# Graph layer with edge filters, per-edge attention over heads and bucketed aggregation

A Trainium2 kernel in raw Bass, and a series of changes to it. Each change is traced through the code, then its result is given.

`prep` sorts 212500 edges into 98 buckets of 128 nodes, and writes edge records and key, value and query tables to DRAM. `edges` walks 928 units of 256 edges in 116 turns of `DEPTH` = 8. The sync queue loads records and gpsimd gathers table rows; vector builds one-hot selectors and multiplies, tensor transposes selectors, expands queries and sums into the four banks of `ag_ps`, and scalar evacuates, scales and exponentiates. Many stages run a fixed number of units ahead through `ahead` or behind through `behind`; semaphores, most of them counting units, order the buffer slots. `keep` copies finished buckets into `aggr`, and `finish` projects them and adds the base rows.

## The inputs

The reference program's inputs, by name, type and shape:

~~~text
x: float32 [12500, 256]
src: int32 [212500]
dst: int32 [212500]
edge_attr_64: float32 [212500, 64]
edge_weight: float32 [212500]
L0_gnn_w1: float32 [64, 256]
L0_gnn_b1: float32 [256]
L0_gnn_w2: float32 [256, 256]
L0_gnn_b2: float32 [256]
L0_gnn_ln_w: float32 [256]
L0_gnn_ln_b: float32 [256]
L0_gnn_wq: float32 [256, 256]
L0_gnn_bq: float32 [256]
L0_gnn_wk: float32 [256, 256]
L0_gnn_bk: float32 [256]
L0_gnn_wv: float32 [256, 256]
L0_gnn_bv: float32 [256]
L0_gnn_wo: float32 [256, 256]
L0_gnn_bo: float32 [256]
L0_gnn_gate: float32 [1]
~~~

## The kernel

This version passes the check below. Parts that the changes do not touch are left out, as marked.

~~~python
from contextlib import ExitStack
import concourse.bass as bass
from concourse import mybir
F32 = mybir.dt.float32
BF16 = mybir.dt.bfloat16
I16 = mybir.dt.int16
I32 = mybir.dt.int32
ALU = mybir.AluOpType
ACT = mybir.ActivationFunctionType
AX_X = mybir.AxisListType.X
P = 128
N = 12500
E = 212500
H = 256
NH, HD = 8, 32
NRBF = 64
EPS = 1e-5
BUCKETS = -(-N // P)
NPAD = BUCKETS * P
LAST_ROWS = N - (BUCKETS - 1) * P
SHIFT = 7
COLS = E // P
TAIL = E - COLS * P
GC = 8
GROUPS = -(-(COLS + 1) // GC)
CPAD = GROUPS * GC
BODY = 16
BODIES = GROUPS // BODY
LASTG = GROUPS - 1
LASTC = COLS - LASTG * GC
RING = 4
NOBUCKET = 200
CHUNKS = ((0, 1), (1, 3), (3, 7), (7, 11), (11, 13))
TMAX = 512
RB = 16
QB = 4
IDS = BUCKETS + 2
VBUCKETS = 62
PAIR_SHIFT = 12
PAIR = 1 << PAIR_SHIFT
NB = 9
BATCHES = -(-BUCKETS // NB)
LASTB = BUCKETS - (BATCHES - 1) * NB
TILE_SLOTS = (3, 4, 6, 7, 9, 10, 12, 13, 14)
QUERY_SLOTS = ((5, 1), (8, 0), (8, 1), (11, 0), (11, 1), (15, 1), (16, 1), (17, 1), (18, 1))
UNIT = 2 * P
USHIFT = 8
DEPTH = 8
UNITS = -(-((E + BUCKETS * (UNIT - 1)) // UNIT) // DEPTH) * DEPTH
SLOTS = UNITS * UNIT
FULL = E // UNIT
REC = H + 4
R_CUT, R_DST, R_LOC = H, H + 1, H + 2
TAB = 3 * H
ZROWS = 16
ZPIECES = UNIT // ZROWS
KVDEPTH = 4
MDEPTH = 4
LAG = 3
QLAG = 1
BANKS = 4
NG = 7
NGROUPS = BUCKETS // NG
QC = 7
QCHUNKS = BUCKETS // QC
QAHEAD = 4
def build(nc, x, src, dst, rbf, weight, w1, b1, w2, b2, ln_w, ln_b, wq, bq, wk, bk, wv, bv, wo, bo, gate, out):
    recs = nc.dram_tensor("records", [SLOTS, REC], F32).ap()
    table = nc.dram_tensor("kvx_table", [NPAD, TAB], F32).ap()
    queries = nc.dram_tensor("query_table", [NPAD, H], F32).ap()
    base = nc.dram_tensor("x_plus_h", [NPAD, H], F32).ap()
    with ExitStack() as ctx:
        def sb(name, shape, dt, stack=ctx):
            return stack.enter_context(nc.sbuf_tensor(name, shape, dt))
        def sem(name):
            return ctx.enter_context(nc.semaphore(name))
# ... lines 77 to 85 left out
def prep(nc, sem, x, src, dst, rbf, weight, w1, b1, w2, b2, ln_w, ln_b, wq, bq, wk, bk, wv, bv, wo, bo,
         gate, recs, table, queries, base, ident, iota1, wos, unit_bucket):
    with ExitStack() as st:
        def sb(name, shape, dt=F32):
            return st.enter_context(nc.sbuf_tensor(name, shape, dt))
        def ps(name, shape, dt=F32):
            return st.enter_context(nc.psum_tensor(name, shape, dt))
# ... lines 93 to 185 left out
        NPAR = 16 * 17
        SEGMENTS = ((0, 1), (1, 2), (2, 3), (3, 7), (7, 9), (9, 10), (10, 11), (11, 12), (12, 13))
# ... lines 188 to 194 left out
        def tiles_of(batch):
            return LASTB if batch == BATCHES - 1 else NB
        def query_tiles(lo, k, late):
            now = [(1, t) for t, slot in enumerate(QUERY_SLOTS) if slot == (k, late) and 1 <= lo <= BATCHES and t < tiles_of(lo - 1)]
            held = [(2, t) for t, slot in enumerate(QUERY_SLOTS) if slot == (k + BODY, late) and 2 <= lo <= BATCHES + 1 and t < tiles_of(lo - 2)]
            return held + now
        block = st.enter_context(nc.Block())
        @block.sync
        def _(sp):
            sp.wait_ge(s["filled"], 3)
            for to, of, loaded in ((src_i, src, "src_loaded"), (dst_i, dst, "edges_loaded"), (wgt, weight, "edges_loaded")):
                sp.dma_start(to[:, 0:COLS], of[0:COLS * P].rearrange("(p t) -> p t", p=P)).then_inc(s[loaded], 16)
                sp.dma_start(to[0:TAIL, COLS:COLS + 1], of[COLS * P:E].rearrange("(p t) -> p t", t=1)).then_inc(s[loaded], 16)
            for to, of in ((w1d[0:NRBF, :], w1), (w1d[NRBF:P, :], w1),
                           (w2s[:], w2.rearrange("(c p) n -> p c n", p=P)), (wos[:], wo.rearrange("(c p) n -> p c n", p=P)),
                           (wqs[:], wq.rearrange("(c p) n -> p c n", p=P)),
                           (wkvs[:, :, 0:H], wk.rearrange("(c p) n -> p c n", p=P)),
                           (wkvs[:, :, H:2 * H], wv.rearrange("(c p) n -> p c n", p=P)),
                           (lnw_b[:], ln_w.partition_broadcast(P)), (lnb_b[:], ln_b.partition_broadcast(P)),
                           (b2b[:], b2.partition_broadcast(P)), (gate_b[:], gate.partition_broadcast(P)),
                           (b1t[:, 0:1], b1[0:P].rearrange("(p a) -> p a", a=1)), (b1t[:, 1:2], b1[P:H].rearrange("(p a) -> p a", a=1)),
                           (bq_b[:], bq.partition_broadcast(P)), (bkv_b[:, 0:H], bk.partition_broadcast(P)),
                           (bkv_b[:, H:2 * H], bv.partition_broadcast(P)), (bo_b[:], bo.partition_broadcast(P))):
                sp.dma_start(to, of).then_inc(s["params_loaded"], 16)
            sp.wait_ge(s["consts"], 2)
            sp.dma_start(recs[FULL * UNIT:, :].rearrange("(u n s) f -> u n (s f)", n=ZPIECES, s=ZROWS),
                         zero[0:UNITS - FULL, :].unsqueeze(1).to_broadcast([UNITS - FULL, ZPIECES, ZROWS * REC])).then_inc(s["zeros_stored"], 16)
            def load(g, q, turned):
                if turned is not None:
                    sp.wait_ge(s["rbf_turned"], turned)
                of = rbf_v[:, g * GC:(g + 1) * GC, :] if isinstance(g, int) else rbf_v[:, bass.ds(g * GC, GC), :]
                sp.dma_start(rbf_in[:, q].rearrange("p (c f) -> p c f", c=GC), of).then_inc(rbf_loaded[q], 16)
            sp.wait_ge(s["filled"], 4)
            for q in range(RING):
                load(q, q, None)
            with sp.Fori(1, GROUPS // RING - 1) as i:
                for q in range(RING):
                    load(i * RING + q, q, i * RING + q - RING + 1)
            for q in range(RING - 1):
                load(LASTG - RING + 1 + q, q, LASTG - 2 * RING + 2 + q)
            sp.wait_ge(s["rbf_turned"], LASTG - RING + 1)
            last_in = rbf_in[:, RING - 1].rearrange("p (c f) -> p c f", c=GC)
            sp.dma_start(last_in[:, 0:LASTC, :], rbf_v[:, LASTG * GC:COLS, :]).then_inc(rbf_loaded[RING - 1], 16)
            sp.dma_start(last_in[0:TAIL, LASTC, :], rbf[COLS * P:E, :]).then_inc(rbf_loaded[RING - 1], 16)
# ... lines 239 to 270 left out
            def power(i, lo, h):
                n = tiles_of(lo)
                pool.wait_ge(s["ve_done"], i * 2 + h + 1)
                pool.tensor_tensor(r0[:, h, 0:n], ve[:, h, 0:n], mhalf[:, 0:n], ALU.pow).then_inc(s["pow_done"], 1)
# ... lines 275 to 286 left out
            def body(i, lo):
                for k in range(BODY):
                    if lo < BATCHES and k in (2, 10):
                        power(i, lo, (2, 10).index(k))
                    scatter(i * BODY + k, k)
# ... lines 292 to 296 left out
        def _(dve):
            steps = [0]
            def link(ins):
                steps[0] += 1
                ins.then_inc(s["v"], 1)
                dve.wait_ge(s["v"], steps[0])
# ... lines 303 to 316 left out
            def tally(m, q):
                dve.scalar_tensor_tensor(equal[:, q * CPAD:(q + 1) * CPAD], pair, ids[:, bass.ds(m, 1)], worth, ALU.is_equal, ALU.mult,
                                         accum_out=both[:, bass.ds(m, 1)]).then_inc(s["tallied"], 1)
# ... lines 320 to 335 left out
            link(dve.tensor_tensor(count[:, VBUCKETS:], above[:, VBUCKETS:BUCKETS], above[:, VBUCKETS + 1:], ALU.subtract))
            dve.tensor_scalar(count[:, VBUCKETS:], count[:, VBUCKETS:], 0.5, None, ALU.mult).then_inc(s["tallied"], 1)
            dve.wait_ge(s["totals"], 1)
            link(dve.tensor_scalar(units_i[:], kv_ps[:, 0:BUCKETS], 1.0, float(UNIT - 1), ALU.max, ALU.add))
# ... lines 340 to 345 left out
            link(dve.tensor_copy(fill_f[:], kv_ps[:, 0:BUCKETS]))
            dve.scalar_tensor_tensor(fill_f[:], units_f[:], float(UNIT), fill_f[:], ALU.mult, ALU.add).then_inc(s["filled_to"], 1)
            dve.wait_ge(s["ends_turned"], 1)
            link(dve.tensor_copy(end_col[:], cs_ps[0:BUCKETS, 0:1]))
# ... lines 350 to 357 left out
            def compare(b, m, chunk, nth):
                lo, hi = CHUNKS[chunk]
                if m == 0 and not (isinstance(nth, int) and nth == 0):
                    dve.wait_ge(s["settled"], nth)
                c0, T = lo * BODY * GC, (hi - lo) * BODY * GC
                dve.tensor_scalar(eq[:, m, 0:T], bucket[:, c0:c0 + T], ids[:, bass.ds(b, 1)], None, ALU.is_equal).then_inc(s["compared"], 1)
            def count_up(b, m, chunk, nth):
                lo, hi = CHUNKS[chunk]
                T = (hi - lo) * BODY * GC
                dve.wait_ge(s["compared"], nth + 1)
                if not (isinstance(nth, int) and nth == 0):
                    dve.wait_ge(s["settled"], nth)
                dve.tensor_tensor_scan(cs_ps[:, 0:T], eq[:, m, 0:T], eq[:, m, 0:T], run[:, bass.ds(b, 1)], ALU.add, ALU.max).then_inc(s["scanned"], 1)
            def settle(b, m, chunk, nth):
                lo, hi = CHUNKS[chunk]
# ... lines 373 to 375 left out
                dve.copy_predicated(pos[:, c0:c0 + T], eq[:, m, 0:T].bitcast(I16), cs_ps[:, 0:T])
                dve.tensor_copy(run[:, bass.ds(b, 1)], cs_ps[:, T - 1:T]).then_inc(s["settled"], 1)
            def row_equal(n):
                if n > 1:
# ... lines 380 to 383 left out
            def row_pick(n):
                if n > 1:
                    dve.wait_ge(s["row_summed"], n - 1)
                for c in range(RB // QB):
                    dve.wait_ge(s["row_ranked"], n * (RB // QB) + c + 1)
                    of = rank_ps[c][:, 0:QB * BUCKETS].rearrange("p (r b) -> p r b", r=QB)
                    dve.tensor_tensor(prod[:, n % 2, c * QB:(c + 1) * QB], eqT[:, n % 2, c * QB:(c + 1) * QB], of, ALU.mult).then_inc(s["row_prod"], 1)
            def row_sum(n):
                dve.wait_ge(s["row_prod"], (n + 1) * (RB // QB))
                dve.tensor_reduce(posT[:, n * RB:(n + 1) * RB], prod[:, n % 2], AX_X, ALU.add).then_inc(s["row_summed"], 1)
            BLOCKS = P // RB
# ... lines 395 to 399 left out
            link(dve.tensor_scalar(src_i, src_i, P - 1, None, ALU.bitwise_and))
            dve.tensor_scalar(meta[:, :, 2], src_i, 1.0, 1.0, ALU.mult, ALU.add).then_inc(s["meta_ready"], 1)
            dve.wait_ge(s["edges_loaded"], 16 * 4)
            dve.tensor_scalar(meta[:, :, 1], dst_i, 1.0, 1.0, ALU.mult, ALU.add).then_inc(s["meta_ready"], 1)
            for n in range(BLOCKS):
                row_pick(n)
# ... lines 406 to 412 left out
            HU = UNITS // 2
# ... lines 414 to 416 left out
            dve.memset(unit_bucket[:, 0:LAG + 1], 0)
            dve.memset(unit_bucket[:, LAG + 1 + UNITS:], 0).then_inc(s["unit_ready"], 1)
            dve.wait_ge(s["params_loaded"], NPAR)
            def statistics(of, i, lo, h, a, b):
# ... lines 421 to 432 left out
            def normaliser(i, lo, h):
                n = tiles_of(lo)
                c = (i * 2 + h) * 5
                dve.wait_ge(s["pow_done"], i * 2 + h + 1)
                dve.tensor_tensor(r2[:, h, 0:n], r0[:, h, 0:n], r0[:, h, 0:n], ALU.mult).then_inc(s["small"], 1)
                dve.wait_ge(s["small"], c + 1)
                dve.tensor_tensor(r2[:, h, 0:n], r2[:, h, 0:n], ve[:, h, 0:n], ALU.mult).then_inc(s["small"], 1)
                dve.wait_ge(s["small"], c + 2)
                dve.tensor_scalar(r2[:, h, 0:n], r2[:, h, 0:n], -0.5, 1.5, ALU.mult, ALU.add).then_inc(s["small"], 1)
                dve.wait_ge(s["small"], c + 3)
                dve.tensor_tensor(rs[:, h, 0:n], r0[:, h, 0:n], r2[:, h, 0:n], ALU.mult).then_inc(s["small"], 1)
                dve.wait_ge(s["small"], c + 4)
                dve.scalar_tensor_tensor(nb[:, h, 0:n], mv[:, h, 0:n, 0], -1.0, rs[:, h, 0:n], ALU.mult, ALU.mult).then_inc(s["small"], 1)
            def prepare(i, lo, k):
                n = tiles_of(lo)
                if k == 0:
                    dve.wait_ge(s["x_loaded"], i * 16 + 16 if lo < BATCHES - 1 else i * 16 + 32)
                    statistics(xg, i, lo, 0, 0, 5)
                if k == 1:
# ... lines 452 to 466 left out
            def finish_xn(i, lo, k):
                n = tiles_of(lo - 1)
                if k == 0:
                    dve.wait_ge(s["z_done"], i * NB if lo < BATCHES else BUCKETS)
                    dve.tensor_tensor(hg[:, 0:n], hg[:, 0:n], lnw_b[:].unsqueeze(1).to_broadcast([P, n, H]), ALU.mult).then_inc(s["lnw_done"], 1)
                if k == 2:
                    dve.wait_ge(s["lnw_done"], i)
                    if lo > 1:
                        dve.wait_ge(s["table_stored"], i * 16 - 16)
                    dve.tensor_tensor(kvx[:, 0:n, 2 * H:3 * H], hg[:, 0:n], lnb_b[:].unsqueeze(1).to_broadcast([P, n, H]), ALU.add).then_inc(s["xn_done"], 1)
            def tables(i, lo, t):
                c = (i - 1) * NB + t
                dve.wait_ge(s["kv_done"], c + 1)
                dve.tensor_tensor(kvx[:, t, 0:2 * H], kv_ps[:, 0:2 * H], bkv_b[:], ALU.add).then_inc(s["kv_out"], 1)
            def query_rows(i, lo, back, t):
                c = (i - back) * NB + t
# ... lines 483 to 524 left out
        def _(pe):
            pe.wait_ge(s["tallied"], VBUCKETS // 2 + 1)
            pe.wait_ge(s["consts"], 11)
            pe.matmul(kv_ps[:, 0:BUCKETS], ones_f[:], count[:], start=True, stop=True)
            pe.matmul(tq_ps[:, 0:BUCKETS], tri_f[:], count[:], start=True, stop=True).then_inc(s["totals"], 1)
            pe.wait_ge(s["chunk_out"], 2)
            pe.transpose(cs_ps[:, P:2 * P], chunk_f, ident[:]).then_inc(s["chunk_turned"], 1)
# ... lines 532 to 535 left out
            HU = UNITS // 2
# ... lines 537 to 559 left out
            pe.wait_ge(s["params_loaded"], NPAR)
            def turn(g, k, i, final):
                pe.wait_ge(rbf_loaded[k % RING], 16 * (GROUPS // RING + 1) if final else (i * (BODY // RING) + k // RING) * 16 + 16)
                if not (isinstance(g, int) and g == 0):
                    pe.wait_ge(s["rT_out"], g)
                for c in range(4):
                    m = pe.transpose(rT_ps[:, c * P:(c + 1) * P], rbf_in[:, k % RING, c * P:(c + 1) * P], ident[:])
                m.then_inc(s["rbf_turned"], 1)
# ... lines 568 to 643 left out
        def _(act):
# ... lines 645 to 656 left out
            def tally(b, q, n):
                if n is not None:
                    act.wait_ge(s["counted"], n)
                act.activation(tallied[:, q * CPAD:(q + 1) * CPAD], bucket[:], ACT.Sign, bias=cut[:, bass.ds(b, 1)],
                               accum_out=above[:, bass.ds(b, 1)]).then_inc(s["counted"], 1)
            for n in range(3):
                tally(VBUCKETS + n, n % 2, n - 1 if n >= 2 else None)
# ... lines 664 to 667 left out
            act.wait_ge(s["params_loaded"], NPAR)
            act.activation(wkvs[:, :, H:2 * H], wkvs[:, :, H:2 * H], ACT.Copy, scale=gate_b[:, 0:1]).then_inc(s["gated"], 1)
            act.activation(bkv_b[:, H:2 * H], bkv_b[:, H:2 * H], ACT.Copy, scale=gate_b[:, 0:1]).then_inc(s["gated"], 1)
            act.wait_ge(s["meta_ready"], 4)
            def evacuate(g, k):
                act.wait_ge(s["rbf_turned"], g + 1)
                if not (isinstance(g, int) and g < 2):
                    act.wait_ge(s["hid_done"], g * 2 - 2)
                act.activation(rT[:, k % 2, :], rT_ps[:], ACT.Copy).then_inc(s["rT_out"], 1)
            def silu(g, k, c):
                act.wait_ge(s["hid_done"], g * 2 + c + 1)
# ... lines 679 to 683 left out
            def place(g, k, i, lo):
# ... lines 685 to 687 left out
                act.activation(rows[:, q, :, H:REC], meta[:, bass.ds(g * GC, GC), :], ACT.Copy)
                act.activation(slot_i[:, q, :], pos[:, bass.ds(g * GC, GC)], ACT.Copy, bias=-1.0).then_inc(s["placed"], 1)
            def prepare(i, lo, k):
                n = tiles_of(lo)
# ... lines 692 to 710 left out
            def store(i, lo):
# ... lines 712 to 714 left out
                act.wait_ge(s["kv_out"], c)
                act.dma_start(table[to, :].rearrange("(t p) f -> p t f", p=P), kvx[:, 0:n, :]).then_inc(s["table_stored"], 16)
            def store_queries(i, lo):
                n = tiles_of(lo - 2)
                to = bass.ds((i - 2) * (NB * P), n * P)
                act.wait_ge(s["q_out"], (i - 1) * NB if lo <= BATCHES else BUCKETS)
                act.dma_start(queries[to, :].rearrange("(t p) f -> p t f", p=P), qf[:, 0:n, :]).then_inc(s["q_stored"], 16)
            evacuate(0, 0)
# ... lines 723 to 726 left out
            def body(i, lo):
# ... lines 728 to 733 left out
                for k in range(BODY):
# ... lines 735 to 744 left out
                    if t is not None:
                        act.wait_ge(s["xnt_ps"], (i - 1) * NB + t + 1)
                        act.activation(xnT[:, t].rearrange("p k e -> p (k e)"), tq_ps[:, 0:H], ACT.Copy).then_inc(s["xnt_sb"], 1)
                    if lo < BATCHES:
                        prepare(i, lo, k)
# ... lines 750 to 757 left out
def edges(nc, sem, recs, table, queries, ident, iota1, unit_bucket, aggr):
    with ExitStack() as st:
        def sb(name, shape, dt=F32):
            return st.enter_context(nc.sbuf_tensor(name, shape, dt))
        def ps(name, shape, dt=F32):
            return st.enter_context(nc.psum_tensor(name, shape, dt))
        rec = sb("urec", [P, DEPTH, 2, REC])
        dst_i = sb("udst", [P, DEPTH, 2], I32)
        zeros_bf = sb("uzeros_bf", [P, H], BF16)
        kvx = sb("ukvx", [P, DEPTH, 2, TAB])
        iota_bf = sb("uiota_bf", [P, P], BF16)
        ohb = sb("uonehot_bf", [P, DEPTH, 2, P], BF16)
        ident_bf = sb("uident_bf", [P, P], BF16)
        oh = sb("uonehot", [P, DEPTH, 2, P])
        ohc = sb("uonehot_cut", [P, DEPTH, 2, P])
        ohT = sb("uonehotT", [P, 2, 2, P])
        sc = sb("uscores", [P, 2, 2, NH])
        mx = sb("umax", [P, 2, 2])
        ex = sb("uexp", [P, 2, 2, NH])
        sm = sb("usum", [P, 2, 2])
        rc = sb("urecip", [P, 2, 2])
        turn_ps = [ps(f"turn_ps{k}", [P, 4, P], BF16) for k in range(2)]
        q_ps = [ps(f"uq_ps{k}", [P, 2, H]) for k in range(2)]
        ag_ps = ps("ag_ps", [P, BANKS, 512])
        s = {n: sem("u_" + n) for n in (
            "zeroed", "narrow", "blank", "dst_ready", "dst_waited", "onehot_ready", "cut_ready", "turned", "ohT_ready", "qe_done",
            "qk_done", "phys_done", "scored", "weighted", "max_done", "exp_ready", "recip_done", "share_ready",
            "av_done", "ag_waited", "ag_done", "kept", "q_waited")}
        rec_in = [sem(f"u_rec_in{k}") for k in range(DEPTH)]
        q_in = sem("u_q_in")
        kvx_in = [sem(f"u_kvx_in{k}") for k in range(DEPTH)]
        TURNS = UNITS // DEPTH
        GATHER_AHEAD, SELECT_AHEAD, TURN_AHEAD = 5, 4, 2
        rec_v = recs.rearrange("(u p j) f -> u p j f", p=P, j=2)
        q_v = queries.rearrange("(b p) f -> p b f", p=P)
        ASKING = QCHUNKS - QAHEAD
        def bank(number):
            return ag_ps[:, bass.ds(nc.s_assert_within(number & (BANKS - 1), 0, BANKS - 1, skip_runtime_bounds_check_because="the mask leaves no more"), 1), 0:H].rearrange("p a f -> p (a f)")
        def turns(eng, body, asking=None):
            for k in range(DEPTH):
                body(k, k, 0, True, False)
            begin = 1
            if asking is not None:
                with eng.Fori(1, ASKING) as i:
                    for k in range(DEPTH):
# ... lines 803 to 809 left out
            for k in range(DEPTH):
                body((TURNS - 1) * DEPTH + k, k, TURNS - 1, False, True)
        def ahead(fn, n, u, k, i, first, last):
            if not (last and k + n >= DEPTH):
                fn(u + n, (k + n) % DEPTH, i + (k + n) // DEPTH, first and k + n < DEPTH)
        def behind(fn, n, u, k, i, first):
            if not (first and k < n):
                fn(u - n, (k - n) % DEPTH, i - (k < n), first)
        block = st.enter_context(nc.Block())
        @block.sync
        def _(sp):
            sp.dma_start(aggr[:, QLAG:QLAG + QC, :], q_v[:, 0:QC, :]).then_inc(q_in, 16)
            def ask(i, k):
                if k == 0:
                    sp.wait_ge(q_in, i * 16 + 32)
                    sp.dma_start(aggr[:, bass.ds(i * QC + (QLAG + QAHEAD * QC), QC), :], q_v[:, bass.ds(i * QC + QAHEAD * QC, QC), :]).then_inc(q_in, 16)
            def unit(u, k, i, first, last):
                if not first:
                    sp.wait_ge(s["phys_done"], u - (DEPTH - 1))
                    sp.wait_ge(s["weighted"], u - (DEPTH - 1))
                    sp.wait_ge(s["cut_ready"], u - (DEPTH - 1))
                sp.dma_start(rec[:, k], rec_v[u] if isinstance(u, int) else rec_v[bass.ds(u, 1)].rearrange("a p j f -> p (a j) f")).then_inc(rec_in[k], 16)
                if first and k == DEPTH - 1:
                    sp.wait_ge(q_in, 16)
                    sp.dma_start(aggr[:, QLAG + QC:QLAG + QAHEAD * QC, :], q_v[:, QC:QAHEAD * QC, :]).then_inc(q_in, 16)
                    sp.wait_ge(q_in, 32)
                    sp.dma_start(aggr[:, QLAG + QAHEAD * QC:QLAG + (QAHEAD + 1) * QC, :], q_v[:, QAHEAD * QC:(QAHEAD + 1) * QC, :]).then_inc(q_in, 16)
            turns(sp, unit, ask)
        @block.gpsimd
        def _(pool):
            def gather(u, k, i, first):
                if first:
                    pool.wait_ge(s["blank"], u + 1)
                else:
                    pool.wait_ge(s["ag_done"], u - (DEPTH - 1))
                pool.wait_ge(s["dst_ready"], u + 1)
                pool.sem_inc(s["dst_waited"], 1)
                for j in range(2):
                    pool.indirect_dma_start(kvx[:, k, j, :], None, table,
                                            bass.IndirectOffsetOnAxis(ap=dst_i[:, k, j:j + 1], axis=0),
                                            bounds_check=NPAD - 1, oob_is_err=False).then_inc(kvx_in[k], 16)
            for k in range(GATHER_AHEAD):
                gather(k, k, 0, True)
            def unit(u, k, i, first, last):
                ahead(gather, GATHER_AHEAD, u, k, i, first, last)
            turns(pool, unit)
        @block.scalar
        def _(act):
            def destinations(u, k, i, first):
                act.wait_ge(rec_in[k], i * 16 + 16)
                act.activation(dst_i[:, k, :], rec[:, k, :, R_DST], ACT.Copy, bias=-1.0).then_inc(s["dst_ready"], 1)
            def evacuate(u, k, i, first):
                act.wait_ge(s["turned"], u + 1)
                if not (first and k < 2):
                    act.wait_ge(s["qe_done"], u - 1)
                act.activation(ohT[:, k % 2], turn_ps[k % 2][:, 0:2, :], ACT.Copy).then_inc(s["ohT_ready"], 1)
            def cut_off(u, k, i, first):
                act.wait_ge(s["onehot_ready"], u + 1)
                if not first:
                    act.wait_ge(s["ag_done"], u - (DEPTH - 1))
                for j in range(2):
                    m = act.activation(ohc[:, k, j, :], ohb[:, k, j, :], ACT.Copy, scale=rec[:, k, j, R_CUT:R_CUT + 1])
                m.then_inc(s["cut_ready"], 1)
            def share(u, k, i, first):
                act.wait_ge(s["recip_done"], u + 1)
                for j in range(2):
                    m = act.activation(oh[:, k, j, :], ohb[:, k, j, :], ACT.Copy, scale=rc[:, k % 2, j:j + 1])
                m.then_inc(s["share_ready"], 1)
            def exponent(u, k, i, first):
                q = k % 2
                act.wait_ge(s["max_done"], u + 1)
                if not (first and k < 2):
                    act.wait_ge(s["av_done"], u - 1)
                for j in range(2):
                    m = act.activation(ex[:, q, j, :], sc[:, q, j, :], ACT.Exp, bias=mx[:, q, j:j + 1], accum_out=sm[:, q, j:j + 1])
                m.then_inc(s["exp_ready"], 1)
            def keep(u, b):
                if isinstance(u, int) and u == 0:
                    act.wait_ge(s["zeroed"], 2)
                else:
                    act.wait_ge(s["ag_done"], u)
                    act.wait_ge(s["kept"], u)
                act.activation(aggr[:, bass.ds(b, 1), :].rearrange("p a f -> p (a f)"), bank(b + (BANKS - 1)), ACT.Copy).then_inc(s["kept"], 1)
            for k in range(GATHER_AHEAD):
                destinations(k, k, 0, True)
            bucket_of = [None] * DEPTH
            for k in range(TURN_AHEAD):
                evacuate(k, k, 0, True)
                cut_off(k, k, 0, True)
            def unit(u, k, i, first, last):
                if k == 0:
                    _, bucket_of[:] = nc.values_load_multi_w_load_instructions(
                        unit_bucket[0:1, 1:DEPTH + 1] if first else unit_bucket[0:1, bass.ds(u + 1, DEPTH)],
                        engines=[mybir.EngineType.Activation], min_val=0, max_val=BUCKETS - 1,
                        skip_runtime_bounds_check_because="the table was clamped to the last bucket where it was written")
                ahead(evacuate, TURN_AHEAD, u, k, i, first, last)
                ahead(cut_off, TURN_AHEAD, u, k, i, first, last)
                ahead(destinations, GATHER_AHEAD, u, k, i, first, last)
                behind(share, 2, u, k, i, first)
                exponent(u, k, i, first)
                if not (first and k < LAG):
                    keep(u - LAG, bucket_of[k])
            turns(act, unit)
            share(UNITS - 2, DEPTH - 2, TURNS - 1, False)
            share(UNITS - 1, DEPTH - 1, TURNS - 1, False)
            _, rest = nc.values_load_multi_w_load_instructions(unit_bucket[0:1, UNITS + 1:UNITS + 1 + DEPTH], engines=[mybir.EngineType.Activation], min_val=0, max_val=BUCKETS - 1,
                        skip_runtime_bounds_check_because="the table was clamped to the last bucket where it was written")
            for n in range(LAG):
                keep(UNITS - LAG + n, rest[n])
            act.wait_ge(s["ag_done"], UNITS)
            act.activation(aggr[:, QLAG + BUCKETS - 1, :], ag_ps[:, (BUCKETS - 1) % BANKS, 0:H], ACT.Copy).then_inc(s["kept"], 1)
        @block.tensor
        def _(pe):
            def turn(u, k, i, first):
                pe.wait_ge(s["onehot_ready"], u + 1)
                if not (first and k < 2):
                    pe.wait_ge(s["ohT_ready"], u - 1)
                for j in range(2):
                    m = pe.transpose(turn_ps[k % 2][:, j, :], ohb[:, k, j, :], ident_bf[:])
                m.then_inc(s["turned"], 1)
            def query(u, k, b, first):
                pe.wait_ge(s["ohT_ready"], u + 1)
                if not (first and k < 2):
                    pe.wait_ge(s["qk_done"], u - 1)
                for j in range(2):
                    m = pe.matmul(q_ps[k % 2][:, j, :], ohT[:, k % 2, j, :], aggr[:, bass.ds(b + QLAG, 1), :].rearrange("p a f -> p (a f)"), start=(j == 0), stop=True, skip_group_check=True)
                m.then_inc(s["qe_done"], 1)
            def aggregate(u, k, former, b, begin):
                if isinstance(u, int) and u == 0:
                    pe.wait_ge(s["zeroed"], 2)
                elif not (isinstance(u, int) and u < 3):
                    pe.wait_ge(s["kept"], u - 2)
                pe.wait_ge(s["cut_ready"], u + 1)
                pe.wait_ge(s["phys_done"], u + 1)
                pe.sem_inc(s["ag_waited"], 1)
                pe.matmul(ag_ps[:, 0, 0:H] if former is None else bank(former + 1), zeros_bf[:, 0:P], zeros_bf[:], start=True, stop=True, skip_group_check=True)
                to = bank(b)
                for j in range(2):
                    pe.matmul(to, ohc[:, k, j, :], kvx[:, k, j, 2 * H:3 * H], start=False, stop=False, skip_group_check=True)
                pe.wait_ge(s["av_done"], u + 1)
                pe.wait_ge(s["share_ready"], u + 1)
                for j in range(2):
                    m = pe.matmul(to, oh[:, k, j, :], kvx[:, k, j, H:2 * H], start=False, stop=(j == 1), skip_group_check=True)
                m.then_inc(s["ag_done"], 1)
            for k in range(TURN_AHEAD):
                turn(k, k, 0, True)
            pe.wait_ge(q_in, 16)
            query(0, 0, 0, True)
            near = [None] * (DEPTH + LAG + 2)
            def unit(u, k, i, first, last):
                ahead(turn, TURN_AHEAD, u, k, i, first, last)
                if k == 0:
                    _, near[:] = nc.values_load_multi_w_load_instructions(
                        unit_bucket[0:1, 0:DEPTH + LAG + 2] if first else unit_bucket[0:1, bass.ds(u, DEPTH + LAG + 2)],
                        engines=[mybir.EngineType.PE], min_val=0, max_val=BUCKETS - 1,
                        skip_runtime_bounds_check_because="the table was clamped to the last bucket where it was written")
                if first and k == QC - 1:
                    pe.wait_ge(q_in, 32)
                if not (last and k + 1 >= DEPTH):
                    query(u + 1, (k + 1) % DEPTH, near[k + LAG + 2], first and k + 1 < DEPTH)
                if not (first and k < LAG):
                    aggregate(u - LAG, (k - LAG) % DEPTH, None if first and k == LAG else near[k], near[k + 1], first)
            def asked(i, k):
                if k == DEPTH - 2:
                    pe.wait_ge(q_in, i * 16 + 32)
                    pe.sem_inc(s["q_waited"], 1)
                elif k is None:
                    pe.wait_ge(q_in, ASKING * 16 + 32)
                    pe.sem_inc(s["q_waited"], 1)
            turns(pe, unit, asked)
            _, rest = nc.values_load_multi_w_load_instructions(unit_bucket[0:1, UNITS:UNITS + DEPTH], engines=[mybir.EngineType.PE], min_val=0, max_val=BUCKETS - 1,
                        skip_runtime_bounds_check_because="the table was clamped to the last bucket where it was written")
            for n in range(LAG):
                aggregate(UNITS - LAG + n, DEPTH - LAG + n, rest[n], rest[n + 1], False)
        @block.vector
        def _(dve):
            def select(u, k, i, first):
                dve.wait_ge(rec_in[k], i * 16 + 16)
                if not first:
                    dve.wait_ge(s["cut_ready"], u - (DEPTH - 1))
                    dve.wait_ge(s["share_ready"], u - (DEPTH - 1))
                    dve.wait_ge(s["turned"], u - (DEPTH - 1))
                for j in range(2):
                    m = dve.tensor_scalar(ohb[:, k, j, :], iota_bf[:], rec[:, k, j, R_LOC:R_LOC + 1], None, ALU.is_equal)
                m.then_inc(s["onehot_ready"], 1)
            def query_key(u, k, i, first):
                q = k % 2
                dve.wait_ge(s["qe_done"], u + 1)
                dve.wait_ge(kvx_in[k], i * 32 + 32)
                dve.tensor_tensor(kvx[:, k, :, 0:H], q_ps[q][:], kvx[:, k, :, 0:H], ALU.mult).then_inc(s["qk_done"], 1)
            def physical(u, k, i, first):
                dve.tensor_tensor(kvx[:, k, :, 2 * H:3 * H], rec[:, k, :, 0:H], kvx[:, k, :, 2 * H:3 * H], ALU.mult).then_inc(s["phys_done"], 1)
            def score(u, k, i, first):
                q = k % 2
                dve.wait_ge(s["qk_done"], u + 1)
                if not (first and k < 2):
                    dve.wait_ge(s["exp_ready"], u - 1)
                dve.tensor_reduce(sc[:, q], kvx[:, k, :, 0:H].rearrange("p j (h d) -> p j h d", h=NH), AX_X, ALU.add).then_inc(s["scored"], 1)
            def weigh(u, k, i, first):
                q = k % 2
                dve.wait_ge(s["scored"], u + 1)
                dve.scalar_tensor_tensor(sc[:, q], sc[:, q], float(HD) ** -0.5, rec[:, k, :, R_CUT:R_CUT + 1].to_broadcast([P, 2, NH]), ALU.mult, ALU.mult).then_inc(s["weighted"], 1)
            def maximum(u, k, i, first):
                q = k % 2
                dve.wait_ge(s["weighted"], u + 1)
                dve.tensor_reduce(mx[:, q], sc[:, q], AX_X, ALU.max, negate=True).then_inc(s["max_done"], 1)
            def invert(u, k, i, first):
                q = k % 2
# ... lines 1018 to 1021 left out
            def attend(u, k, i, first):
                q = k % 2
                dve.wait_ge(s["exp_ready"], u + 1)
                dve.tensor_tensor(kvx[:, k, :, H:2 * H].rearrange("p j (h d) -> p j h d", h=NH),
                                  kvx[:, k, :, H:2 * H].rearrange("p j (h d) -> p j h d", h=NH),
                                  ex[:, q].unsqueeze(3).to_broadcast([P, 2, NH, HD]), ALU.mult).then_inc(s["av_done"], 1)
            dve.tensor_copy(ident_bf[:], ident[:]).then_inc(s["narrow"], 1)
            dve.tensor_copy(iota_bf[:], iota1[:]).then_inc(s["narrow"], 1)
            for k in range(GATHER_AHEAD):
                dve.memset(kvx[:, k], 0.0).then_inc(s["blank"], 1)
            dve.wait_ge(s["narrow"], 2)
            for k in range(SELECT_AHEAD):
# ... lines 1034 to 1036 left out
            for k in range(GATHER_AHEAD, DEPTH):
                dve.memset(kvx[:, k], 0.0).then_inc(s["blank"], 1)
            def unit(u, k, i, first, last):
                query_key(u, k, i, first)
                physical(u, k, i, first)
                ahead(select, SELECT_AHEAD, u, k, i, first, last)
                score(u, k, i, first)
                behind(invert, 1, u, k, i, first)
                weigh(u, k, i, first)
                maximum(u, k, i, first)
                behind(attend, 1, u, k, i, first)
            turns(dve, unit)
            U = UNITS
# ... lines 1050 to 1052 left out
def finish(nc, sem, base, out, ident, wos, aggr):
    with ExitStack() as st:
        def sb(name, shape, dt=F32):
            return st.enter_context(nc.sbuf_tensor(name, shape, dt))
        def ps(name, shape, dt=F32):
            return st.enter_context(nc.psum_tensor(name, shape, dt))
# ... lines 1059 to 1069 left out
        PAIRS = NGROUPS // 2
# ... lines 1071 to 1080 left out
        def _(sp):
            def store(g, q):
                sp.wait_ge(s["summed"], g * NG + NG)
                to = out_v[g] if isinstance(g, int) else out_v[bass.ds(g, 1)].rearrange("a p t f -> p (a t) f")
                sp.dma_start(to, ot[:, q]).then_inc(stored[q], 16)
            def group(g, q, i, first, last):
                if not first:
                    store(g - 2, q)
                of = base_v[g] if isinstance(g, int) else base_v[bass.ds(g, 1)].rearrange("a p t f -> p (a t) f")
                sp.dma_start(bs[:, q], of).then_inc(base_in[q], 16)
            pairs(sp, group)
            store(NGROUPS - 2, 0)
            sp.wait_ge(s["summed"], BUCKETS)
            whole = (BUCKETS - 1) * P
            sp.dma_start(out[(NGROUPS - 1) * NG * P:whole, :].rearrange("(t p) f -> p t f", p=P), ot[:, 1, 0:NG - 1, :]).then_inc(stored[1], 16)
            sp.dma_start(out[whole:N, :], ot[0:LAST_ROWS, 1, NG - 1, :]).then_inc(stored[1], 16)
            sp.wait_ge(stored[0], 16 * PAIRS)
            sp.wait_ge(stored[1], 16 * (PAIRS + 1))
        @block.scalar
        def _(act):
            def group(g, q, i, first, last):
                for t in range(NG):
                    b = (q * NG + t) % 2
                    act.wait_ge(s["turned"], g * NG + t + 1)
                    if not (first and q * NG + t < 2):
                        act.wait_ge(s["projected"], g * NG + t - 1)
                    act.activation(agT[:, b], t_ps[b][:, 0:2, :], ACT.Copy).then_inc(s["turned_out"], 1)
            pairs(act, group)
        @block.tensor
        def _(pe):
            def transposed(g, q, t, first):
                b = (q * NG + t) % 2
                if t == 0:
                    pe.wait_ge(s["copied"], g + 1)
                if not (first and q * NG + t < 2):
                    pe.wait_ge(s["turned_out"], g * NG + t - 1)
                for c in range(2):
                    m = pe.transpose(t_ps[b][:, c, :], ag[:, q, t, c * P:(c + 1) * P], ident[:])
                m.then_inc(s["turned"], 1)
            def group(g, q, i, first, last):
                if first and q == 0:
                    transposed(0, 0, 0, True)
                for t in range(NG):
                    b = (q * NG + t) % 2
                    if t + 1 < NG:
                        transposed(g, q, t + 1, first)
                    elif not (last and q == 1):
                        transposed(g + 1, 1 - q, 0, first and q == 0)
                    pe.wait_ge(s["turned_out"], g * NG + t + 1)
                    if not (first and q * NG + t < 2):
                        pe.wait_ge(s["summed"], g * NG + t - 1)
                    for c in range(2):
                        m = pe.matmul(o_ps[b][:, 0:H], agT[:, b, c, :], wos[:, c, :], start=(c == 0), stop=(c == 1))
                    m.then_inc(s["projected"], 1)
            pairs(pe, group)
        @block.vector
        def _(dve):
            def copy(g, q, first):
                if not first:
                    dve.wait_ge(s["turned"], g * NG - NG)
                of = aggr[:, QLAG + g * NG:QLAG + (g + 1) * NG, :] if isinstance(g, int) else aggr[:, bass.ds(g * NG + QLAG, NG), :]
                dve.tensor_copy(ag[:, q], of).then_inc(s["copied"], 1)
            def group(g, q, i, first, last):
                if first and q == 0:
                    copy(0, 0, True)
                if not (last and q == 1):
                    copy(g + 1, 1 - q, first and q == 0)
                dve.wait_ge(base_in[q], i * 16 + 16)
                if not first:
                    dve.wait_ge(stored[q], i * 16)
                for t in range(NG):
                    b = (q * NG + t) % 2
                    dve.wait_ge(s["projected"], g * NG + t + 1)
                    dve.tensor_tensor(ot[:, q, t, :], o_ps[b][:, 0:H], bs[:, q, t, :], ALU.add).then_inc(s["summed"], 1)
            pairs(dve, group)
_INS = ["x", "src", "dst", "edge_attr_64", "edge_weight", "L0_gnn_w1", "L0_gnn_b1", "L0_gnn_w2", "L0_gnn_b2", "L0_gnn_ln_w",
        "L0_gnn_ln_b", "L0_gnn_wq", "L0_gnn_bq", "L0_gnn_wk", "L0_gnn_bk", "L0_gnn_wv", "L0_gnn_bv", "L0_gnn_wo", "L0_gnn_bo",
        "L0_gnn_gate"]
def kernel(**inputs):
# ... lines 1160 to 1165 left out
    for name in _INS:
        a = _np.ascontiguousarray(inputs[name])
        arrays[f"in_{name}"] = a
        args.append(nc.dram_tensor(f"in_{name}", a.shape, _mybir.dt.from_np(a.dtype), kind="ExternalInput").ap())
    args.append(nc.dram_tensor("out", (N, H), F32, kind="ExternalOutput").ap())
# ... lines 1171 to 1174 left out
~~~

## The check

Each version is built for the chip and then run in the instruction-level simulator with its race detector on. The run must end, and the outputs must be finite and agree with the reference within bounds. A version can fail by a data race (a PSUM bank conflict among them), a semaphore race, a deadlock, NaN or inf, wrong values, a read of memory that it has not written, or a refusal by the build. The simulator fills memory that was never written with NaN and refuses most reads of bytes that still belong to an earlier tile.

## Change 1, to the kernel above

This one passes the check and is taken as given; some later changes start from it.

~~~diff
--- before.py
+++ after.py
@@ -770,7 +770,7 @@
         ident_bf = sb("uident_bf", [P, P], BF16)
         oh = sb("uonehot", [P, DEPTH, 2, P])
         ohc = sb("uonehot_cut", [P, DEPTH, 2, P])
-        ohT = sb("uonehotT", [P, 2, 2, P])
+        ohT = sb("uonehotT", [P, 4, 2, P])
         sc = sb("uscores", [P, 2, 2, NH])
         mx = sb("umax", [P, 2, 2])
         ex = sb("uexp", [P, 2, 2, NH])
~~~

## Change 2, to the kernel above

~~~diff
--- before.py
+++ after.py
@@ -787,7 +787,7 @@
         q_in = sem("u_q_in")
         kvx_in = [sem(f"u_kvx_in{k}") for k in range(DEPTH)]
         TURNS = UNITS // DEPTH
-        GATHER_AHEAD, SELECT_AHEAD, TURN_AHEAD = 5, 4, 2
+        GATHER_AHEAD, SELECT_AHEAD, TURN_AHEAD, OUT_AHEAD, ASK_AHEAD = 5, 4, 3, 2, 2
         rec_v = recs.rearrange("(u p j) f -> u p j f", p=P, j=2)
         q_v = queries.rearrange("(b p) f -> p b f", p=P)
         ASKING = QCHUNKS - QAHEAD
~~~

The change raises `TURN_AHEAD` from 2 to 3 and defines `OUT_AHEAD` and `ASK_AHEAD`, which nothing reads yet. Two things are to be checked: whether `evacuate` three units ahead always has its `qe_done` count from a `query` that the tensor queue can reach, and whether the two slots each of `turn_ps` and `ohT` are free whenever `turn` and `evacuate` write them.

In its unit u, scalar now runs `evacuate` for u + 3, which waits for `qe_done` at u + 2. That count is `query` of u + 1, in the tensor's unit u, behind `turn` of u + 3 and ahead of `aggregate`. This `turn` needs `ohT_ready` u + 2, from scalar's unit u − 2, and `select` of u + 3, from vector's unit u − 1. The `query` also needs `qk_done` u, from vector's unit u − 1, reached after `exponent` of u − 3. `aggregate` of u − 4, queued earlier, needs `share` of u − 4 from scalar's unit u − 2. `cut_off` of u + 3, next in the scalar queue, needs that `select` and `ag_done` u − 4, which is `aggregate` of u − 5 from tensor's unit u − 2. Every link leads to an earlier scalar unit, so the waits are met.

`turn` of v waits for `ohT_ready` v − 1, the evacuation of v − 2 from that `turn_ps` slot. `evacuate` of v waits for `qe_done` v − 1, the reading of v − 2 from that `ohT` slot. The neighbouring slot is another tensor; the unchanged kernel already lets `turn` of 1 overlap `evacuate` of 0, so the banks differ. Both slots are free when written.

Verdict: it passes the check.

Result: the version passed the check.

## Change 3, on top of change 1

~~~diff
--- before.py
+++ after.py
@@ -776,8 +776,8 @@
         ex = sb("uexp", [P, 2, 2, NH])
         sm = sb("usum", [P, 2, 2])
         rc = sb("urecip", [P, 2, 2])
-        turn_ps = [ps(f"turn_ps{k}", [P, 4, P], BF16) for k in range(2)]
-        q_ps = [ps(f"uq_ps{k}", [P, 2, H]) for k in range(2)]
+        turn_ps = ps("turn_ps", [P, 2, 4, P], BF16)
+        q_ps = [ps(f"uq_ps{k}", [P, 2, H]) for k in range(3)]
         ag_ps = ps("ag_ps", [P, BANKS, 512])
         s = {n: sem("u_" + n) for n in (
             "zeroed", "narrow", "blank", "dst_ready", "dst_waited", "onehot_ready", "cut_ready", "turned", "ohT_ready", "qe_done",
@@ -787,7 +787,7 @@
         q_in = sem("u_q_in")
         kvx_in = [sem(f"u_kvx_in{k}") for k in range(DEPTH)]
         TURNS = UNITS // DEPTH
-        GATHER_AHEAD, SELECT_AHEAD, TURN_AHEAD = 5, 4, 2
+        GATHER_AHEAD, SELECT_AHEAD, TURN_AHEAD, CUT_AHEAD, ASK_AHEAD = 5, 4, 3, 2, 2
         rec_v = recs.rearrange("(u p j) f -> u p j f", p=P, j=2)
         q_v = queries.rearrange("(b p) f -> p b f", p=P)
         ASKING = QCHUNKS - QAHEAD
@@ -860,9 +860,9 @@
                 act.activation(dst_i[:, k, :], rec[:, k, :, R_DST], ACT.Copy, bias=-1.0).then_inc(s["dst_ready"], 1)
             def evacuate(u, k, i, first):
                 act.wait_ge(s["turned"], u + 1)
-                if not (first and k < 2):
-                    act.wait_ge(s["qe_done"], u - 1)
-                act.activation(ohT[:, k % 2], turn_ps[k % 2][:, 0:2, :], ACT.Copy).then_inc(s["ohT_ready"], 1)
+                if not (first and k < 4):
+                    act.wait_ge(s["qe_done"], u - 3)
+                act.activation(ohT[:, k % 4], turn_ps[:, k % 2, 0:2, :], ACT.Copy).then_inc(s["ohT_ready"], 1)
             def cut_off(u, k, i, first):
                 act.wait_ge(s["onehot_ready"], u + 1)
                 if not first:
@@ -895,7 +895,8 @@
             bucket_of = [None] * DEPTH
             for k in range(TURN_AHEAD):
                 evacuate(k, k, 0, True)
-                cut_off(k, k, 0, True)
+                if k < CUT_AHEAD:
+                    cut_off(k, k, 0, True)
             def unit(u, k, i, first, last):
                 if k == 0:
                     _, bucket_of[:] = nc.values_load_multi_w_load_instructions(
@@ -903,7 +904,7 @@
                         engines=[mybir.EngineType.Activation], min_val=0, max_val=BUCKETS - 1,
                         skip_runtime_bounds_check_because="the table was clamped to the last bucket where it was written")
                 ahead(evacuate, TURN_AHEAD, u, k, i, first, last)
-                ahead(cut_off, TURN_AHEAD, u, k, i, first, last)
+                ahead(cut_off, CUT_AHEAD, u, k, i, first, last)
                 ahead(destinations, GATHER_AHEAD, u, k, i, first, last)
                 behind(share, 2, u, k, i, first)
                 exponent(u, k, i, first)
@@ -925,14 +926,14 @@
                 if not (first and k < 2):
                     pe.wait_ge(s["ohT_ready"], u - 1)
                 for j in range(2):
-                    m = pe.transpose(turn_ps[k % 2][:, j, :], ohb[:, k, j, :], ident_bf[:])
+                    m = pe.transpose(turn_ps[:, k % 2, j, :], ohb[:, k, j, :], ident_bf[:])
                 m.then_inc(s["turned"], 1)
             def query(u, k, b, first):
                 pe.wait_ge(s["ohT_ready"], u + 1)
-                if not (first and k < 2):
-                    pe.wait_ge(s["qk_done"], u - 1)
+                if not (first and k < 3):
+                    pe.wait_ge(s["qk_done"], u + 1 - (2 if k < 2 else 5 if k == 2 else 3))
                 for j in range(2):
-                    m = pe.matmul(q_ps[k % 2][:, j, :], ohT[:, k % 2, j, :], aggr[:, bass.ds(b + QLAG, 1), :].rearrange("p a f -> p (a f)"), start=(j == 0), stop=True, skip_group_check=True)
+                    m = pe.matmul(q_ps[k % 3][:, j, :], ohT[:, k % 4, j, :], aggr[:, bass.ds(b + QLAG, 1), :].rearrange("p a f -> p (a f)"), start=(j == 0), stop=True, skip_group_check=True)
                 m.then_inc(s["qe_done"], 1)
             def aggregate(u, k, former, b, begin):
                 if isinstance(u, int) and u == 0:
@@ -955,18 +956,20 @@
                 turn(k, k, 0, True)
             pe.wait_ge(q_in, 16)
             query(0, 0, 0, True)
-            near = [None] * (DEPTH + LAG + 2)
+            near = [None] * (DEPTH + LAG + 1 + ASK_AHEAD)
             def unit(u, k, i, first, last):
                 ahead(turn, TURN_AHEAD, u, k, i, first, last)
                 if k == 0:
                     _, near[:] = nc.values_load_multi_w_load_instructions(
-                        unit_bucket[0:1, 0:DEPTH + LAG + 2] if first else unit_bucket[0:1, bass.ds(u, DEPTH + LAG + 2)],
+                        unit_bucket[0:1, 0:DEPTH + LAG + 1 + ASK_AHEAD] if first else unit_bucket[0:1, bass.ds(u, DEPTH + LAG + 1 + ASK_AHEAD)],
                         engines=[mybir.EngineType.PE], min_val=0, max_val=BUCKETS - 1,
                         skip_runtime_bounds_check_because="the table was clamped to the last bucket where it was written")
-                if first and k == QC - 1:
+                if first and k == 0:
+                    query(1, 1, near[LAG + 2], True)
+                if first and k == QC - ASK_AHEAD:
                     pe.wait_ge(q_in, 32)
-                if not (last and k + 1 >= DEPTH):
-                    query(u + 1, (k + 1) % DEPTH, near[k + LAG + 2], first and k + 1 < DEPTH)
+                if not (last and k + ASK_AHEAD >= DEPTH):
+                    query(u + ASK_AHEAD, (k + ASK_AHEAD) % DEPTH, near[k + LAG + 1 + ASK_AHEAD], first and k + ASK_AHEAD < DEPTH)
                 if not (first and k < LAG):
                     aggregate(u - LAG, (k - LAG) % DEPTH, None if first and k == LAG else near[k], near[k + 1], first)
             def asked(i, k):
@@ -996,7 +999,7 @@
                 q = k % 2
                 dve.wait_ge(s["qe_done"], u + 1)
                 dve.wait_ge(kvx_in[k], i * 32 + 32)
-                dve.tensor_tensor(kvx[:, k, :, 0:H], q_ps[q][:], kvx[:, k, :, 0:H], ALU.mult).then_inc(s["qk_done"], 1)
+                dve.tensor_tensor(kvx[:, k, :, 0:H], q_ps[k % 3][:], kvx[:, k, :, 0:H], ALU.mult).then_inc(s["qk_done"], 1)
             def physical(u, k, i, first):
                 dve.tensor_tensor(kvx[:, k, :, 2 * H:3 * H], rec[:, k, :, 0:H], kvx[:, k, :, 2 * H:3 * H], ALU.mult).then_inc(s["phys_done"], 1)
             def score(u, k, i, first):
~~~

The change puts both `turn_ps` slots in one tensor, deepens `q_ps` to three and `ohT` use to four, and issues transposes three and queries two units ahead. Two things are to be checked: whether `turn` and `evacuate` never access the PSUM bank of `turn_ps` at once, and whether `query` waits on `qk_done` for the last reader of its `q_ps` slot.

`turn_ps` is now `[P, 2, 4, P]` in BF16, 2 × 4 × 128 × 2 = 2048 bytes: both slots lie in one PSUM bank. The tensor queue opens with `turn` of 0, whose second transpose lifts `turned` to 1, and goes on to `turn` of 1. The guard `if not (first and k < 2):` exempts that call from `ohT_ready`; it needs only `onehot_ready` at 2. Scalar's `evacuate` of 0 waits for `turned` at 1 alone, then reads `turn_ps[:, k % 2, 0:2, :]` in slot 0. Nothing orders this read against the transposes into slot 1, across the same 128 partitions. The Trainium skill's PSUM page forbids two engines on one bank and quadrant at once, even on disjoint bytes.

`query` uses `q_ps[k % 3]`. For k = 0 and 1 the slot's previous user is two units back (k = 6 and 7), for k = 2 it is five back, otherwise three; the `qk_done` expression uses 2, 5 and 3, so that place holds. The first evacuation already races the second unit's transposes for the bank.

Verdict: it fails with a data race.

Result: the version failed with a data race.

~~~text
PsumBankConflict: PSUM bank conflict (core 0): Activation READ(turn_ps) and the earlier PE WRITE(turn_ps) both use PSUM bank 0, partitions 0-31, and nothing orders them: the earlier instruction is PE instruction #5880 and engine Activation is only synchronized with PE instructions through #5878. Two engines may not access one 2048-byte PSUM bank within the same 32-partition quadrant at the same time, reads included and whether or not their bytes overlap (here partitions 0-127 on PE and 0-127 on Activation): the bank is one single-ported RAM per partition and the hardware does not arbitrate. On trn2 the NEFF runs to completion and NRT reports TRAINIUM_NC_ERROR_TYPE_PSUM_COLLISION (NRT_EXEC_COMPLETED_WITH_ERR, code 1004), a colliding read can return corrupted data and a colliding Activation or DVE write is mostly dropped; measured for every pairing of a PE write, an Activation read or write and a DVE read or write in one block, clean across quadrants and across banks. Order the two with a semaphore wait, or put them on different banks. (neuron-cc's scheduler fences such pairs, in a pass concourse does not run; Tile serializes the accesses to each PSUM bank.)
[cut]
~~~

## Change 4, to the kernel above

~~~diff
--- before.py
+++ after.py
@@ -787,7 +787,7 @@
         q_in = sem("u_q_in")
         kvx_in = [sem(f"u_kvx_in{k}") for k in range(DEPTH)]
         TURNS = UNITS // DEPTH
-        GATHER_AHEAD, SELECT_AHEAD, TURN_AHEAD = 5, 4, 2
+        GATHER_AHEAD, SELECT_AHEAD, TURN_AHEAD, CUT_AHEAD, ASK_AHEAD = 5, 4, 3, 2, 2
         rec_v = recs.rearrange("(u p j) f -> u p j f", p=P, j=2)
         q_v = queries.rearrange("(b p) f -> p b f", p=P)
         ASKING = QCHUNKS - QAHEAD
~~~

The change sets `TURN_AHEAD` to 3 and adds the names `CUT_AHEAD` and `ASK_AHEAD`, while `cut_off` and `query` keep their present arguments. Two things are to be checked: whether the opening `turn` and `evacuate` calls for a third unit can complete through `ohT_ready` and `qe_done`, and whether `cut_off` three units ahead finds its `onehot_ready` and `ag_done` counts without a circular wait.

The tensor queue opens with `turn` of 0, 1 and 2, then `pe.wait_ge(q_in, 16)` and `query(0, 0, 0, True)`. Only the third `turn` waits for an evacuation, `ohT_ready` at 1, which `evacuate` of 0 gives after `turned` 1. `evacuate` of 2 waits for `turned` 3 and `qe_done` 1; the latter is `query` of 0, which needs `ohT_ready` 1 and the sync queue's first, unconditional load. The third unit completes. In unit u, `evacuate` of u + 3 takes `qe_done` u + 2 from `query` of u + 1, which stands ahead of that unit's `aggregate`. That `query` needs `ohT_ready` u + 2 from scalar's unit u − 2 and `qk_done` u from vector's unit u − 1.

`cut_off` of u + 3 runs in scalar's unit u. Its `onehot_ready` u + 4 comes from `select` in vector's unit u − 1, whose `query_key` needs `query` of u − 1 from tensor's unit u − 2. Its `ag_done` u − 4 is `aggregate` of u − 5, also tensor's unit u − 2, needing `share` of u − 5 from scalar's unit u − 3. That `aggregate` is the last reader of the `ohc` slot, eight units back. No wait returns to scalar's unit u.

Verdict: it passes the check.

Result: the version passed the check.

## Change 5, on top of change 1

~~~diff
--- before.py
+++ after.py
@@ -787,7 +787,7 @@
         q_in = sem("u_q_in")
         kvx_in = [sem(f"u_kvx_in{k}") for k in range(DEPTH)]
         TURNS = UNITS // DEPTH
-        GATHER_AHEAD, SELECT_AHEAD, TURN_AHEAD = 5, 4, 2
+        GATHER_AHEAD, SELECT_AHEAD, TURN_AHEAD, CUT_AHEAD, ASK_AHEAD = 5, 4, 3, 2, 2
         rec_v = recs.rearrange("(u p j) f -> u p j f", p=P, j=2)
         q_v = queries.rearrange("(b p) f -> p b f", p=P)
         ASKING = QCHUNKS - QAHEAD
@@ -895,7 +895,8 @@
             bucket_of = [None] * DEPTH
             for k in range(TURN_AHEAD):
                 evacuate(k, k, 0, True)
-                cut_off(k, k, 0, True)
+                if k < CUT_AHEAD:
+                    cut_off(k, k, 0, True)
             def unit(u, k, i, first, last):
                 if k == 0:
                     _, bucket_of[:] = nc.values_load_multi_w_load_instructions(
@@ -903,7 +904,7 @@
                         engines=[mybir.EngineType.Activation], min_val=0, max_val=BUCKETS - 1,
                         skip_runtime_bounds_check_because="the table was clamped to the last bucket where it was written")
                 ahead(evacuate, TURN_AHEAD, u, k, i, first, last)
-                ahead(cut_off, TURN_AHEAD, u, k, i, first, last)
+                ahead(cut_off, CUT_AHEAD, u, k, i, first, last)
                 ahead(destinations, GATHER_AHEAD, u, k, i, first, last)
                 behind(share, 2, u, k, i, first)
                 exponent(u, k, i, first)
~~~

The change runs `turn` and `evacuate` three units ahead, holds `cut_off` at two through `CUT_AHEAD`, and defines `ASK_AHEAD` without using it. Two things are to be checked: whether `cut_off` still runs once per unit in order, so that `cut_ready` counts units, and whether the `qe_done` wait in `evacuate` is met without a cycle and protects the `ohT` slot.

The scalar queue's opening loop runs `evacuate` for k = 0, 1, 2, and under `if k < CUT_AHEAD:` runs `cut_off` for 0 and 1. Unit u then cuts unit u + 2, and `ahead` drops only k = 6 and 7 of the last turn. That gives units 0, 1 and 2 to 927: 928 calls in ascending order on one strict FIFO queue, one increment each. `cut_ready` at n therefore means units 0 to n − 1 are cut, which is what `aggregate` (`u + 1`) and `select` (`u - (DEPTH - 1)`) count on.

`evacuate` of u + 3 writes the `ohT` slot last read by `query` of u + 1, whose increment makes `qe_done` u + 2, exactly the count awaited. That `query` sits in tensor's unit u, ahead of `aggregate`. It needs `ohT_ready` u + 2 from scalar's unit u − 2 and `qk_done` u from vector's unit u − 1. The earlier `aggregate` of u − 4 needs `share` of u − 4, also scalar's unit u − 2. At the start, `evacuate` of 2 needs `turned` 3 and `query` of 0, and the tensor queue's opening gives both after `evacuate` of 0. No circle forms and the slot is protected.

Verdict: it passes the check.

Result: the version passed the check.
